# A change to a kernel

A Trainium2 kernel in raw Bass. Each change is traced through the code before it is run; then its result is given, and at the end why.

## The inputs

From the reference program:

~~~python
kernel_name = 'mk_adaln_d1_jaxref_r8_d6f58e'
~~~

The reference program's inputs, by name, type and shape:

~~~text
L0_attn_x: float32 [4, 512, 128]
L0_attn_w_qkv: float32 [384, 128]
L0_attn_b_qkv: float32 [384]
L0_attn_w_out: float32 [128, 128]
L0_attn_b_out: float32 [128]
L0_attn_q_gamma: float32 [16, 8]
L0_attn_k_gamma: float32 [16, 8]
L0_ffn_w_gate: float32 [352, 128]
L0_ffn_w_up: float32 [352, 128]
L0_ffn_w_down: float32 [128, 352]
L0_c: float32 [4, 128]
L0_wmod: float32 [128, 768]
~~~

## The kernel

This version passes the check below. Parts that the changes do not touch are left out, as marked.

~~~python
from contextlib import ExitStack
import numpy as np
import concourse.bass as bass
from concourse import mybir
F32 = mybir.dt.float32
BF16 = mybir.dt.bfloat16
I32 = mybir.dt.int32
ALU = mybir.AluOpType
ACT = mybir.ActivationFunctionType
AX = mybir.AxisListType
P = 128
QB = 16
LN_EPS = 1e-5
# ... lines 14 to 20 left out
LN1_STATS, LN1_RSTD, LN1_APPLY, X_TURN, X_MODULATE = 0, 1, 2, 3, 4
PROJECT = (5, 13)
# ... lines 23 to 33 stand in the diff
W_SCALE, W_ROUND, W_TURN, W_COPY = (25, 27, 29), (26, 28, 30), (8, 10, 12), (9, 11, 13)
def rope_tables(length, heads, dim):
    half = dim // 2
    inv = (1.0 / ROPE_THETA ** (np.arange(half, dtype=np.float32) / half)).astype(np.float32)
# ... lines 38 to 43 left out
def adaln_block(nc, x_in, w_qkv, b_qkv, w_out, b_out, q_gamma, k_gamma, w_gate, w_up, w_down, c_in, w_mod, out):
    B, L, C = x_in.shape
    H, D = q_gamma.shape
    I = w_gate.shape[0]
    T = L // P
    G = H // 4
    U = G * T
    NI = (I + P - 1) // P
# ... lines 52 to 57 stand in the diff
    MAX_ROW = SLOTS * D
    CONSTS = 7
    SCALE = 1.0 / float(np.sqrt(np.float32(D)))
    assert C == P and H * D == P and L == 512 and I % (2 * QB) == 0
    ctx = ExitStack()
    with ctx:
        def sb(name, shape, dt=F32):
            return ctx.enter_context(nc.sbuf_tensor(name, shape, dt))
        def psum(name, shape, dt=F32):
            return ctx.enter_context(nc.psum_tensor(name, shape, dt))
        def sem(name):
            return ctx.enter_context(nc.semaphore(name))
# ... lines 70 to 80 left out
        parts_dram = nc.dram_tensor("parts_scratch", (2, 3, D, H, L), BF16, kind="Internal").ap()
        x_sb = sb("x_sb", [P, B, T, C])
# ... lines 83 to 102 left out
        modb = sb("modb", [P, B, 4, C])
# ... lines 104 to 109 left out
        mv = sb("mv", [P, 2, T, 2])
        lnv = sb("lnv", [P, 2, T])
        rstd = sb("rstd", [P, 2, T])
# ... lines 113 to 121 left out
        q_stack = sb("q_stack", [K_ROWS, 2, H, L], BF16)
        k_stack = sb("k_stack", [K_ROWS, 2, H, L], BF16)
        v_sb = sb("v_sb", [P, 2, T * H, 32])
        probs = sb("probs", [P, 4, 2, L])
        oT = sb("oT", [P, L])
        den = sb("den", [P, T * 4])
        o_tok = sb("o_tok", [P, T, C])
# ... lines 129 to 135 stand in the diff
        h2 = n2[:, :, :].rearrange("p t c -> p (t c)")
        amax = sb("amax", [P, WQ // QB])
# ... lines 138 to 143 left out
        xq = h2
        xqT = sb("xqT", [P, L])
# ... lines 146 to 153 left out
        hq = sb("hq", [P, NI * P])
        hqT = sb("hqT", [P, NI, P])
        ffn_out = sb("ffn_out", [P, C])
        sc = psum("scores", [P, 2, 2, L])
        ps_o = psum("ps_o", [P, L])
        ps_p = psum("ps_p", [P, L])
        ps_t = psum("ps_t", [P, L])
# ... lines 161 to 177 left out
        s_ln2_stats, s_ln2_rstd = sem("ln2_stats_ready"), sem("ln2_rstd_ready")
# ... lines 179 to 182 left out
        s_t_full, s_t_free = sem("tail_bank_full"), sem("tail_bank_free")
# ... lines 184 to 193 left out
        s_pv = sem("pv_done")
        s_ot = sem("o_copied")
        s_xr = sem("residual_base_ready")
        s_x2 = sem("x2_ready")
        s_h2 = sem("h2_ready")
        s_qa = sem("quant_scaled")
        s_qb = sem("quant_rounded")
        s_sig_e, s_sig_c, s_sig = sem("sigmoid_exp_done"), sem("sigmoid_capped"), sem("sigmoid_done")
        s_hid = sem("hidden_ready")
        s_mx_full, s_mx_free = sem("max_scores_full"), sem("max_scores_free")
# ... lines 204 to 210 stand in the diff
        def parts_done(p, s, i=2):
            return 3 * (2 * p + s) + i + 1
# ... lines 213 to 216 left out
        def p_bank(p, i):
            if p == 0 and i in (K_USE, KSS_USE):
                return ps_o
            return ps_f if p == 0 and i == V_USE else ps_p
        def project_at(p, s):
# ... lines 222 to 266 stand in the diff
            return 3 + q_order[key]
        block = ctx.enter_context(nc.Block())
        @block.sync
        def _(sp):
            sp.dma_start(x_sb[:, 0], x_in[0].rearrange("(t p) c -> p t c", p=P)).then_inc(s_x[0], 16)
            sp.dma_start(ident[:, :], ident_dram).then_inc(s_w, 16)
            sp.dma_start(w_rows[:, 0:3, :], w_qkv.rearrange("(i p) c -> p i c", p=C)).then_inc(s_w, 16)
            sp.dma_start(w_rows[:, 3, :], w_out).then_inc(s_w, 16)
            sp.dma_start(cT[:, :], c_in.rearrange("b c -> c b"), allow_slow_non_contiguous=True).then_inc(s_small, 16)
            sp.dma_start(wmod, w_mod).then_inc(s_small, 16)
            sp.dma_start(bias_qk[:, :], b_qkv[0:2 * C].rearrange("(i c) -> c i", c=C),
                         allow_slow_non_contiguous=True).then_inc(s_tables, 16)
            sp.dma_start(cos[:, :], cos_dram).then_inc(s_tables, 16)
# ... lines 280 to 290 left out
            def load_ffn_weights():
# ... lines 292 to 294 left out
                for i, w in ((0, w_gate), (1, w_up)):
                    for n in range(NI):
                        rows = min(P, I - n * P)
                        at = (i * NI + n) * P
                        sp.dma_start(ffn_rows[0:rows, at:at + C], w[n * P:n * P + rows, :]).then_inc(s_fw, 16)
                sp.dma_start(ffn_rows[:, 2 * NI * P:2 * NI * P + I], w_down).then_inc(s_fw, 16)
            def store_parts(p, s):
# ... lines 302 to 312 left out
                src = parts_dram[s].rearrange("a d h n -> a d (h n)")
                for first, count, q_part in ((0, 3, 0), (3, 2, 1), (5, 1, 2)):
                    rows = stack[first * D:(first + count) * D, par].rearrange("r h n -> r (h n)")
                    if s:
                        sp.dma_start(rows, src[0:count].rearrange("a d m -> (a d) m")).then_inc(s_stack[par], 16)
                    else:
                        same = src[q_part].unsqueeze(0).broadcast_to([count, D, H * L])
                        sp.dma_start(rows, same).then_inc(s_stack[par], 16)
            def max_rows(b):
                sp.wait_ge(s_mx_parts, b + 1)
                for i in range(3):
                    row = q_stack[MAX_ROW + i:MAX_ROW + i + 1, b % 2].rearrange("o h (t n) -> o (h t) n", t=T)
# ... lines 325 to 331 stand in the diff
                    unsafe = sp.value_load(flag[0:1, 0:1], min_val=0, max_val=1)
                if 0 <= b < B:
                    with sp.If(unsafe > 0):
                        max_rows(b)
                for tick in range(2 * U):
                    for s in range(2):
                        if b + 1 < B and tick == project_at(b + 1, s) + PARTS:
# ... lines 339 to 350 stand in the diff
                if use:
                    pe.wait_ge(free, use)
# ... lines 353 to 360 left out
            pe.matmul(ps_p[:, B:2 * B], wmod[:, C:2 * C], sil[:, :], start=True, stop=True).then_inc(s_p_full, 1)
# ... lines 362 to 366 left out
            def ffn_weights(i):
                pe.wait_ge(s_qb, i + 1)
                bank(s_f_full, s_f_free, i)
                for n in range(NI):
                    at = (i * NI + n) * P
# ... lines 372 to 394 left out
            def values(p):
                if p:
                    pe.wait_ge(s_rms_read, 2 * p + 2)
                for t in range(T):
                    ins = pe.matmul(p_bank(p, V_USE)[:, t * P:(t + 1) * P], hT[:, t * P:(t + 1) * P], w_T[:, 2, :],
# ... lines 400 to 414 stand in the diff
                if b:
                    pe.wait_ge(s_exp, 2 * U * b)
                for h in range(H):
                    if H * b + h:
                        pe.wait_ge(s_mx_free, H * b + h)
                    for t in range(T):
                        ins = pe.matmul(sc[:, t // 2, t % 2, :], q_stack[0:MAX_ROW, b % 2, h, t * P:(t + 1) * P],
                                        k_stack[0:MAX_ROW, b % 2, h, :], start=True, stop=True)
                    ins.then_inc(s_mx_full, 1)
                pe.wait_ge(s_mx_free, H * (b + 1))
# ... lines 425 to 465 stand in the diff
                psum_bank, _, free, _, need = ffn_bank(f, key, t)
                if need:
# ... lines 468 to 475 stand in the diff
            def hq_turn(f, t):
                pe.wait_ge(s_qb, quant(f, t) + 1)
                out_bank = ffn_use(f, "h", t)
                for n in range(NI):
                    ins = pe.transpose(out_bank[:, n * P:(n + 1) * P], hq[:, n * P:(n + 1) * P], ident[:, :])
                ins.then_inc(s_f_full, 1)
            def down(f, t):
                pe.wait_ge(s_f_free, ffn_bank(f, "h", t)[3] + 1)
                out_bank = ffn_use(f, "d", t)
                for n in range(NI):
                    ins = pe.matmul(out_bank[:, 0:C], hqT[:, n, :], wd_T[:, n, :], start=(n == 0), stop=(n == NI - 1))
                ins.then_inc(s_f_full, 1)
            for b in range(-1, B + 2):
# ... lines 489 to 496 left out
                for tick in range(2 * U):
                    u, second = divmod(tick, 2)
                    if 0 <= b < B:
                        if not second and u + 1 < U:
                            scores(b, u + 1, 0)
# ... lines 502 to 510 stand in the diff
                        for s in range(2):
                            if tick == project_at(b + 1, s):
# ... lines 513 to 516 left out
                            values(b + 1)
                    if b == 0 and tick in MOD_ROWS:
# ... lines 519 to 541 stand in the diff
            def link(ins):
                nonlocal steps
                steps += 1
                ins.then_inc(s_act, 1)
                act.wait_ge(s_act, steps)
            act.preload_act_table_set("natural_log_exp_and_others")
            act.wait_ge(s_small, 32)
            act.activation(sil_e[:, :], cT[:, :], ACT.Exp, scale=-1.0).then_inc(s_sil_e, 1)
# ... lines 550 to 560 stand in the diff
                               scale=1.0 / D).then_inc(s_rms_read, 1)
                act.wait_ge(s_rms_read, 2 * p + s + 1)
                act.activation(rms_inv[:, s, :], rms_inv[:, s, :], ACT.Exp, scale=-0.5).then_inc(s_rms, 1)
            def softmax_exp(b, u, j):
                n = 2 * (U * b + u) + j
                act.wait_ge(s_sc, n + 1)
                if n >= 4:
                    act.wait_ge(s_pv, n // 2 - 1)
                act.activation(probs[:, n % 4], sc[:, j], ACT.Exp).then_inc(s_exp, 1)
            def copy_gate_up(f, t, half):
                psum_bank, full, free, n, _ = ffn_bank(f, f"g{half}", t)
                act.wait_ge(full, n + 1)
                if T * f + t >= 2 and half == 0:
                    act.wait_ge(s_hid, T * f + t - 1)
                act.activation(gu[:, t % 2, :, half * IH:(half + 1) * IH],
                               psum_bank[:, 0:2 * IH].rearrange("p (a n) -> p a n", a=2), ACT.Copy).then_inc(free, 1)
                if half:
                    act.wait_ge(free, n + 1)
                    act.activation(sig[:, t % 2], gu[:, t % 2, 0, :], ACT.Exp, scale=-1.0).then_inc(s_sig_e, 1)
            def sigmoid(f, t):
                act.wait_ge(s_sig_c, T * f + t + 1)
                link(act.activation(sig[:, t % 2], sig[:, t % 2], ACT.Ln, bias=1.0))
                act.activation(sig[:, t % 2], sig[:, t % 2], ACT.Exp, scale=-1.0).then_inc(s_sig, 1)
            for b in range(-1, B + 2):
                for n in range(2) if 0 <= b < B else ():
                    softmax_exp(b, 0, n)
                for tick in range(2 * U):
                    if 0 <= b < B and tick + 2 < 2 * U:
                        softmax_exp(b, tick // 2 + 1, tick % 2)
                    if b + 1 < B:
                        if tick == LN1_RSTD:
                            norm_rstd(0, b + 1)
                        for s in range(2):
                            if tick == project_at(b + 1, s) + RMS:
# ... lines 595 to 609 stand in the diff
            def link(ins):
                nonlocal steps
                steps += 1
                ins.then_inc(s_dve, 1)
                dve.wait_ge(s_dve, steps)
            dve.memset(q_stack[:, 0].rearrange("p h n -> p (h n)").bitcast(F32), 0.0).then_inc(s_q0, 1)
# ... lines 616 to 619 left out
            dve.tensor_tensor(sil[:, :], cT[:, :], sil_e[:, :], ALU.mult).then_inc(s_sil, 1)
# ... lines 621 to 630 left out
            dve.tensor_copy(w_T[:, :, :].rearrange("p i c -> p (i c)"), ps_p[:, :]).then_inc(s_w_T, 1)
            dve.wait_ge(s_p_full, 2)
            dve.tensor_copy(shift_a[:, :], ps_p[:, 0:B])
            dve.tensor_scalar(scale_a[:, :], ps_p[:, B:2 * B], 1.0, None, ALU.add).then_inc(s_mod_a, 1)
            dve.wait_ge(s_mod_a, 1)
            def score_bound():
                dve.wait_ge(s_const, 16 * CONSTS)
                link(dve.tensor_tensor(gam_rows[0:1, 0, :], gam_rows[0:1, 0, :], gam_rows[0:1, 1, :], ALU.mult))
                link(dve.tensor_reduce(bound[0:1, 0:1], gam_rows[0:1, 0, :], AX.X, ALU.max, apply_absolute_value=True))
# ... lines 640 to 650 stand in the diff
                dve.wait_ge(s_ln1_rstd, p + 1)
                for t in range(T):
                    ins = dve.tensor_scalar(xn[:, t, :], x_sb[:, p, t, :], mv[:, 0, t, 0:1], rstd[:, 0, t:t + 1],
                                            ALU.subtract, ALU.mult)
                ins.then_inc(s_xn, 1)
            def x_modulate(p):
                dve.wait_ge(s_p_full, p_use(p, XT_USE) + 1)
                dve.tensor_scalar(hT[:, :], ps_p[:, :], scale_a[:, p:p + 1], shift_a[:, p:p + 1],
                                  ALU.mult, ALU.add).then_inc(s_hT, 1)
# ... lines 660 to 672 left out
            def normalise(p, s):
# ... lines 674 to 676 left out
                if p and 2 * p + s > 2:
                    last = (p, 0) if s else (p - 1, 1)
# ... lines 679 to 684 left out
                ins = dve.tensor_tensor(rest[:, :], normed, parts[:, s, 0, :], ALU.subtract)
# ... lines 686 to 693 left out
            def values(p):
# ... lines 695 to 701 left out
                for t in range(T):
                    ins = dve.tensor_tensor(v_sb[:, p % 2, t * H:(t + 1) * H, 0:D],
# ... lines 704 to 720 left out
            def quant_scale(src, blocks, count):
                slot = count % 2
                if count >= 2:
                    dve.wait_ge(s_qb, count - 1)
                n = blocks * QB
                s3 = src.rearrange("p (b k) -> p b k", k=QB)
                wide = lambda a: a.unsqueeze(2).broadcast_to([P, blocks, QB])
                link(dve.tensor_reduce(amax[:, 0:blocks], s3, AX.X, ALU.max, apply_absolute_value=True))
                dve.tensor_scalar(bscale[:, slot, 0:blocks], amax[:, 0:blocks], 1.0 / 6.0, 1e-12, ALU.mult, ALU.max)
                link(dve.tensor_scalar(bshrunk[:, 0:blocks], amax[:, 0:blocks], TIE_DOWN / 6.0, 1e-12 * TIE_DOWN,
                                       ALU.mult, ALU.max))
                link(dve.reciprocal(brecip[:, 0:blocks], bshrunk[:, 0:blocks]))
                link(dve.tensor_tensor(qn[:, slot, 0:n].rearrange("p (b k) -> p b k", k=QB), s3,
                                       wide(brecip[:, 0:blocks]), ALU.mult))
                link(dve.tensor_scalar(qm[:, slot, 0:n].bitcast(I32), qn[:, slot, 0:n].bitcast(I32), EXP_MASK, None,
                                       ALU.bitwise_and))
                dve.tensor_scalar(qm[:, slot, 0:n], qm[:, slot, 0:n], 1.0, HALF_STEP, ALU.max, ALU.mult).then_inc(s_qa, 1)
# ... lines 738 to 748 left out
            def row_maxima(b):
# ... lines 750 to 756 left out
                dve.tensor_copy(max_turned[:, :], sc[0:H * T, 0, 0, 0:P]).then_inc(s_mx_step, 1)
# ... lines 758 to 762 left out
                dve.wait_ge(s_mx_step, 4 * b + 3)
                dve.tensor_copy(max_parts[:, 1, :], max_rest[:, :]).then_inc(s_mx_step, 1)
# ... lines 765 to 804 stand in the diff
            def hidden(f, t):
                dve.wait_ge(s_sig, T * f + t + 1)
                link(dve.tensor_tensor(hid[:, :], gu[:, t % 2, 0, :], sig[:, t % 2], ALU.mult))
                dve.tensor_tensor(hid[:, :], gu[:, t % 2, 1, :], hid[:, :], ALU.mult).then_inc(s_hid, 1)
                dve.wait_ge(s_hid, T * f + t + 1)
                quant_scale(hid[:, :], NH, quant(f, t))
            def copy_hq(f, t):
                psum_bank, full, free, n, _ = ffn_bank(f, "h", t)
                dve.wait_ge(full, n + 1)
                dve.tensor_copy(hqT[:, :, :].rearrange("p n c -> p (n c)"), psum_bank[:, 0:NI * P]).then_inc(free, 1)
            def gate_out(f, t):
                psum_bank, full, free, n, _ = ffn_bank(f, "d", t)
                dve.wait_ge(full, n + 1)
                if T * f + t:
                    dve.wait_ge(s_y, T * f + t)
                dve.tensor_tensor(ffn_out[:, :], psum_bank[:, 0:C], modb[:, f, 3, :], ALU.mult).then_inc(free, 1)
            for b in range(-1, B + 2):
# ... lines 822 to 824 left out
                if 0 <= b < B:
# ... lines 826 to 851 stand in the diff
                            x_modulate(p)
# ... lines 853 to 863 left out
                    if b == 0 and tick in W_SCALE:
# ... lines 865 to 891 stand in the diff
            def link(ins):
                nonlocal steps
                steps += 1
                ins.then_inc(s_pool, 1)
                pool.wait_ge(s_pool, steps)
# ... lines 897 to 902 left out
            pool.memset(flat(k_stack[32:64, 0]), TWO_ONES).then_inc(s_clear, 1)
# ... lines 904 to 916 left out
            def square(p, s):
# ... lines 918 to 920 left out
                pool.tensor_tensor(rot_sq[:, s, :], rot[:, s, :], rot[:, s, :], ALU.mult).then_inc(s_sq, 1)
# ... lines 922 to 926 left out
            def residual_base(p):
                if p == 0:
                    pool.wait_ge(s_mod, 1)
# ... lines 930 to 940 stand in the diff
                    pool.wait_ge(s_qb, count)
                pool.wait_ge(s_qa, count + 1)
                link(pool.tensor_tensor(qr[:, 0:n], qn[:, slot, 0:n], qm[:, slot, 0:n], ALU.add))
                link(pool.tensor_tensor(qr[:, 0:n], qr[:, 0:n], qm[:, slot, 0:n], ALU.subtract))
                pool.tensor_tensor(dst.rearrange("p (b k) -> p b k", k=QB), qr[:, 0:n].rearrange("p (b k) -> p b k", k=QB),
                                   bscale[:, slot, 0:blocks].unsqueeze(2).broadcast_to([P, blocks, QB]),
                                   ALU.mult).then_inc(s_qb, 1)
# ... lines 948 to 969 stand in the diff
                                square(b + 1, s)
# ... lines 971 to 999 left out
~~~

## The check

Each version is built for the chip and then run in the instruction-level simulator with its race detector on. The run must end, and the outputs must be finite and agree with the reference within bounds. A version can fail by a data race, a semaphore race, a deadlock, NaN or inf, wrong values, a read of memory that it has not written, or a refusal by the build. The simulator fills memory that was never written with NaN and refuses most reads of bytes that still belong to an earlier tile. The race detector takes semaphore waits and drains, with what follows from them, as order. Queue order serves between TensorE's matmuls and transposes, except in the row-tile case below; on another engine it does not order a compute instruction's write after an earlier compute instruction's read, whatever the distance. It also counts as data races, when nothing orders them, two engines on one PSUM bank and 32-partition quadrant, reads included; two matmuls from different row tiles of one tiling mode into one bank and quadrant; and two Pool instructions in which different Q7 cores both read or both write the same 16 partitions, the cores being counted from each operand's start partition. A wait on an engine's compute instruction covers its earlier compute instructions. Most reads of SBUF or PSUM bytes last written under another tensor's name are refused, padding included.

## Change 1, to the kernel above

~~~diff
--- before.py
+++ after.py
@@ -23,11 +23,12 @@
 FIRST_PROJECT = (5, 6)
 TERMS, SQUARE, SUM_SQUARES, RMS, NORMALISE, SPLIT, PARTS = 1, 2, 5, 6, 7, 9, 10
 VALUES, FIRST_VALUES, BOUND = 21, 7, 9
-TAIL_COPY, TAIL_TURN, TAIL_DIVIDE = 0, 1, 2
-CHANNELS_TURN, CHANNELS_COPY, PROJECT_OUT, GATE_A, RESIDUAL = 3, 4, 5, 6, 7
-LN2_STATS, LN2_RSTD, LN2_APPLY = 8, 9, 10
-XQ_SCALE, XQ_ROUND, XQ_TURN, XQ_COPY = 13, 15, 19, 20
-TILE_FIRST, TILE_PITCH, LATE_PITCH = 21, 8, 4
+COPY, TURN, DIVIDE, C_TURN, C_COPY, PROJECT_OUT, GATE_A, RESIDUAL = range(8)
+LN2_STATS, LN2_RSTD, LN2_APPLY, XQ_SCALE, XQ_ROUND, XQ_TURN, XQ_COPY, FIRST, PITCH = range(8, 17)
+WHOLE = (0, 1, 2, 3, 4, 5, 6, 7, 8, 9, 10, 13, 15, 20, 20, 22, 8)
+BEFORE_LAST = (0, 1, 2, 3, 4, 5, 6, 7, 8, 9, 10, 13, 15, 19, 20, 21, 4)
+HALF_1 = (0, 1, 2, 3, 4, 5, 6, 7, 8, 9, 10, 11, 12, 15, 16, 21, 4)
+HALF_2 = (0, 1, 2, 3, 4, 5, 6, 7, 8, 9, 10, 11, 12, 15, 16, 17, 4)
 GATE_UP, GU_COPY, CAP, SIGMOID, HIDDEN, ROUND = (0, 2), (1, 3), 4, 5, 6, 8
 H_TURN, H_COPY, DOWN, GATE_B, ADD, STORE = 12, 13, 14, 15, 16, 17
 MOD_ROWS, CLEAR_SECOND, MOD_FINISH, BASE_0 = (1, 3, 5, 7), 8, 11, 16
@@ -52,6 +53,7 @@
     IH = I // 2
     IL = I - (NI - 1) * P
     NX, NH = C // QB, I // QB
+    X2S = 3
     SLOTS = 6
     K_ROWS = 96
     STACK_LOADS = 2 * 3
@@ -129,7 +131,7 @@
         xr = sb("xr", [P, 2, T, C])
         attn_out = sb("attn_out", [P, T, C])
         o_cT = attn_out[:, :, :].rearrange("p t c -> p (t c)")
-        x2 = sb("x2", [P, 2, T, C])
+        x2 = sb("x2", [P, X2S, T, C])
         mod_t1, mod_t2 = x2[:, 0], x2[:, 1]
         WQ = T * C
         n2 = sb("n2", [P, T, C])
@@ -204,7 +206,7 @@
         s_mx_step = sem("max_split_step")
         s_mx_turned, s_mx_parts, s_mx_stored = sem("max_turned"), sem("max_parts_ready"), sem("max_rows_stored")
         s_y = sem("y_ready")
-        s_out = [sem(f"output_stored_{i}") for i in range(2)]
+        s_out = [sem(f"output_stored_{i}") for i in range(X2S)]
         P0, T0, F0 = 2, B, 3
         XT_USE, Q_USE, QSS_USE, K_USE, KSS_USE, V_USE = range(6)
         FIRST_ORDER = (XT_USE, Q_USE, K_USE, V_USE, QSS_USE, KSS_USE)
@@ -222,45 +224,53 @@
             return (PROJECT if p else FIRST_PROJECT)[s]
         def values_at(p):
             return VALUES if p else FIRST_VALUES
-        def tile_at(f, t):
-            return TILE_FIRST + (TILE_PITCH if f < B - 2 else LATE_PITCH) * t
-        def following(b, tick):
-            return [(f, 2 * U * (b - 1 - f) + tick) for f in (b - 2, b - 1) if 0 <= f < B]
+        jobs = [(b, 0, T) for b in range(B - 1)] + [(B - 1, 0, T // 2), (B - 1, T // 2, T // 2)]
+        J = len(jobs)
+        stages = [WHOLE] * (B - 2) + [BEFORE_LAST, HALF_1, HALF_2]
+        def units_done(j, g):
+            b, t0, nt = jobs[j]
+            return U * b + G * t0 + nt * (g + 1)
+        def groups_due(b, tick, stage):
+            return [(j, g) for j in range(J) for g in range(G)
+                    if 2 * U * b + tick - 2 * units_done(j, g) == stages[j][stage]]
+        def jobs_due(b, tick, stage):
+            return [j for j in range(J) if 2 * U * b + tick - 2 * units_done(j, G - 1) == stages[j][stage]]
+        def tiles_due(b, tick, after):
+            return [(f, t0 + i) for j, (f, t0, nt) in enumerate(jobs) for i in range(nt)
+                    if 2 * U * b + tick - 2 * units_done(j, G - 1) == stages[j][FIRST] + stages[j][PITCH] * i + after]
         t_order, f_order, g_order, q_order = {}, {}, {}, {}
         for b in range(B + 2):
             for tick in range(2 * U):
-                for g in range(G - 1):
-                    if b < B and tick == 2 * T * (g + 1) + TAIL_TURN:
-                        t_order[b, "g", g] = len(t_order)
-                for f, r in following(b, tick):
-                    for key, at in (((f, "g", G - 1), TAIL_TURN), ((f, "c"), CHANNELS_TURN), ((f, "p"), PROJECT_OUT),
-                                    ((f, "x"), XQ_TURN)):
-                        if r == at:
-                            t_order[key] = len(t_order)
-                    if r == XQ_SCALE:
-                        q_order[f, "x"] = len(q_order)
-                    for t in range(T):
-                        for key, at in (("g0", GATE_UP[0]), ("g1", GATE_UP[1]), ("h", H_TURN), ("d", DOWN)):
-                            if r == tile_at(f, t) + at:
-                                order = g_order if key[0] == "g" and f >= B - 2 else f_order
-                                order[f, key, t] = len(order)
-                        if r == tile_at(f, t) + HIDDEN:
-                            q_order[f, t] = len(q_order)
+                for j, g in groups_due(b, tick, TURN):
+                    t_order[j, "g", g] = len(t_order)
+                for key, stage in (("c", C_TURN), ("p", PROJECT_OUT), ("x", XQ_TURN)):
+                    for j in jobs_due(b, tick, stage):
+                        t_order[j, key] = len(t_order)
+                for j in jobs_due(b, tick, XQ_SCALE):
+                    q_order[j, "x"] = len(q_order)
+                for key, after in (("g0", GATE_UP[0]), ("g1", GATE_UP[1]), ("h", H_TURN), ("d", DOWN)):
+                    for f, t in tiles_due(b, tick, after):
+                        order = g_order if key[0] == "g" and f >= B - 2 else f_order
+                        order[f, key, t] = len(order)
+                for f, t in tiles_due(b, tick, HIDDEN):
+                    q_order[f, t] = len(q_order)
         def ffn_bank(f, key, t):
             gate = key[0] == "g" and f >= B - 2
             order, base = (g_order, 0) if gate else (f_order, F0)
             full, free = (s_g_full, s_g_free) if gate else (s_f_full, s_f_free)
             late = (sc[:, 0, 0], sc[:, 0, 1], sc[:, 1, 0], sc[:, 1, 1]) if gate else (ps_f[:, :], ps_o[:, :], ps_t[:, :])
-            def bank_of(f, k):
-                if f == B - 1:
+            def bank_of(f, t, k):
+                if f == B - 1 and t >= T // 2:
                     return k % len(late)
                 return len(late) if gate else 0
             n = order[f, key, t]
-            mine = bank_of(f, n)
-            before = [i for (g, _, _), i in order.items() if i < n and bank_of(g, i) == mine]
+            mine = bank_of(f, t, n)
+            before = [i for (g, _, u), i in order.items() if i < n and bank_of(g, u, i) == mine]
             need = base + 1 + max(before) if before else base
-            bank = ps_p[:, :] if gate and f < B - 1 else late[mine]
+            bank = ps_p[:, :] if mine == 4 else late[mine]
             return bank, full, free, base + n, need
+        def job_of(f, t):
+            return max(j for j in range(J) if jobs[j][0] == f and jobs[j][1] <= t)
         def t_use(*key):
             return T0 + t_order[key]
         def quant(*key):
@@ -325,7 +335,7 @@
                     sp.dma_start(row, max_parts[:, i, :]).then_inc(s_mx_stored, 16)
             def store_out(f, t):
                 sp.wait_ge(s_y, T * f + t + 1)
-                sp.dma_start(out[f, t * P:(t + 1) * P, :], x2[:, f % 2, t, :]).then_inc(s_out[f % 2], 16)
+                sp.dma_start(out[f, t * P:(t + 1) * P, :], x2[:, f % X2S, t, :]).then_inc(s_out[f % X2S], 16)
             for b in range(-1, B + 2):
                 if b == 0:
                     sp.wait_ge(s_flag, 1)
@@ -339,12 +349,10 @@
                             store_parts(b + 1, s)
                     if b == 0 and tick == CLEAR_SECOND + 1:
                         load_ffn_weights()
-                    for f, r in following(b, tick):
-                        for t in range(T):
-                            if r == tile_at(f, t) + STORE:
-                                store_out(f, t)
-            for i in range(2):
-                sp.wait_ge(s_out[i], 16 * T * ((B - i + 1) // 2))
+                    for f, t in tiles_due(b, tick, STORE):
+                        store_out(f, t)
+            for i in range(X2S):
+                sp.wait_ge(s_out[i], 16 * T * ((B - i + X2S - 1) // X2S))
         @block.tensor
         def _(pe):
             def bank(full, free, use):
@@ -400,15 +408,24 @@
                                     start=True, stop=True)
                 ins.then_inc(s_p_full, 1)
             def scores(b, u, j):
-                g, kt, n = u // T, u % T, 2 * (U * b + u) + j
+                n = 2 * (U * b + u) + j
                 if u == 0 and j == 0:
                     pe.wait_ge(s_stack[b % 2], 16 * STACK_LOADS * (b // 2 + 1))
                 if n >= 2:
                     pe.wait_ge(s_exp, n - 1)
-                for i in range(2):
-                    h = 4 * g + 2 * j + i
-                    ins = pe.matmul(sc[:, j, i, :], k_stack[:, b % 2, h, kt * P:(kt + 1) * P],
-                                    q_stack[:, b % 2, h, :], start=True, stop=True)
+                if b < B - 1:
+                    g, kt = u // T, u % T
+                    for i in range(2):
+                        h = 4 * g + 2 * j + i
+                        ins = pe.matmul(sc[:, j, i, :], k_stack[:, b % 2, h, kt * P:(kt + 1) * P],
+                                        q_stack[:, b % 2, h, :], start=True, stop=True)
+                else:
+                    half, g, kt = 2 * u // U, u * 2 // T % G, 2 * u % T + j
+                    for i in range(4):
+                        h, at = 4 * g + i, i % 2 * (L // 2)
+                        ins = pe.matmul(sc[:, j, i // 2, at:at + L // 2], k_stack[:, b % 2, h, kt * P:(kt + 1) * P],
+                                        q_stack[:, b % 2, h, half * (L // 2):(half + 1) * (L // 2)],
+                                        start=True, stop=True)
                 ins.then_inc(s_sc, 1)
             def row_maxima(b):
                 pe.wait_ge(s_stack[b % 2], 16 * STACK_LOADS * (b // 2 + 1))
@@ -425,41 +442,58 @@
                 pe.transpose(sc[0:H * T, 0, 0, 0:P], neg_max[:, :], ident[:, :]).then_inc(s_mx_turned, 1)
                 pe.wait_ge(s_mx_stored, 16 * 3 * (b + 1))
             def weigh_values(b, u):
-                g, kt, n = u // T, u % T, U * b + u
+                n = U * b + u
                 pe.wait_ge(s_exp, 2 * n + 2)
                 if u == 0:
                     pe.wait_ge(s_v, b + 1)
-                if kt == 0 and G * b + g:
-                    pe.wait_ge(s_ot, G * b + g)
-                for i in range(4):
-                    ins = pe.matmul(ps_o[32 * i:32 * i + 32, :], v_sb[:, b % 2, kt * H + 4 * g + i, :],
-                                    probs[:, (2 * n + i // 2) % 4, i % 2, :], start=(kt == 0), stop=(kt == T - 1))
+                if b < B - 1:
+                    g, kt = u // T, u % T
+                    if kt == 0 and G * b + g:
+                        pe.wait_ge(s_ot, G * b + g)
+                    for i in range(4):
+                        ins = pe.matmul(ps_o[32 * i:32 * i + 32, :], v_sb[:, b % 2, kt * H + 4 * g + i, :],
+                                        probs[:, (2 * n + i // 2) % 4, i % 2, :], start=(kt == 0), stop=(kt == T - 1))
+                else:
+                    half, g = 2 * u // U, u * 2 // T % G
+                    if 2 * u % T == 0:
+                        pe.wait_ge(s_ot, G * (b + half) + g)
+                    for j in range(2):
+                        kt = 2 * u % T + j
+                        for i in range(4):
+                            at = i % 2 * (L // 2)
+                            ins = pe.matmul(ps_o[32 * i:32 * i + 32, 0:L // 2],
+                                            v_sb[:, b % 2, kt * H + 4 * g + i, :],
+                                            probs[:, (2 * n + j) % 4, i // 2, at:at + L // 2],
+                                            start=(kt == 0), stop=(kt == T - 1))
                 ins.then_inc(s_pv, 1)
-            def group_turn(b, g):
-                if b == 0 and g == 0:
+            def group_turn(j, g):
+                if j == 0 and g == 0:
                     pe.wait_ge(s_const, 16 * CONSTS)
-                pe.wait_ge(s_ot, G * b + g + 1)
-                bank(s_t_full, s_t_free, t_use(b, "g", g))
+                pe.wait_ge(s_ot, G * j + g + 1)
+                bank(s_t_full, s_t_free, t_use(j, "g", g))
                 width = 4 * (D + 1)
-                for t in range(T):
+                for t in range(jobs[j][2]):
                     ins = pe.matmul(ps_t[:, t * width:(t + 1) * width], oT[:, t * P:(t + 1) * P], sel[:, :],
                                     start=True, stop=True)
                 ins.then_inc(s_t_full, 1)
-            def channels_turn(b):
-                bank(s_t_full, s_t_free, t_use(b, "c"))
-                for t in range(T):
+            def channels_turn(j):
+                _, t0, nt = jobs[j]
+                bank(s_t_full, s_t_free, t_use(j, "c"))
+                for t in range(t0, t0 + nt):
                     ins = pe.transpose(ps_t[:, t * P:(t + 1) * P], o_tok[:, t, :], ident[:, :])
                 ins.then_inc(s_t_full, 1)
-            def project_out(b):
-                bank(s_t_full, s_t_free, t_use(b, "p"))
-                for t in range(T):
+            def project_out(j):
+                _, t0, nt = jobs[j]
+                bank(s_t_full, s_t_free, t_use(j, "p"))
+                for t in range(t0, t0 + nt):
                     ins = pe.matmul(ps_t[:, t * P:(t + 1) * P], o_cT[:, t * P:(t + 1) * P], w_T[:, 3, :],
                                     start=True, stop=True)
                 ins.then_inc(s_t_full, 1)
-            def xq_turn(f):
-                pe.wait_ge(s_qb, quant(f, "x") + 1)
-                bank(s_t_full, s_t_free, t_use(f, "x"))
-                for t in range(T):
+            def xq_turn(j):
+                _, t0, nt = jobs[j]
+                pe.wait_ge(s_qb, quant(j, "x") + 1)
+                bank(s_t_full, s_t_free, t_use(j, "x"))
+                for t in range(t0, t0 + nt):
                     ins = pe.transpose(ps_t[:, t * P:(t + 1) * P], xq[:, t * C:(t + 1) * C], ident[:, :])
                 ins.then_inc(s_t_full, 1)
             def ffn_use(f, key, t):
@@ -468,8 +502,8 @@
                     pe.wait_ge(free, need)
                 return psum_bank
             def gate_up(f, t, half):
-                if t == 0 and half == 0:
-                    pe.wait_ge(s_t_free, t_use(f, "x") + 1)
+                if half == 0:
+                    pe.wait_ge(s_t_free, t_use(job_of(f, t), "x") + 1)
                 out_bank = ffn_use(f, f"g{half}", t)
                 pe.matmul(out_bank[:, 0:2 * IH], xqT[:, t * P:(t + 1) * P], wgu[:, half].rearrange("p a n -> p (a n)"),
                           start=True, stop=True).then_inc(ffn_bank(f, f"g{half}", t)[1], 1)
@@ -502,9 +536,8 @@
                             scores(b, u + 1, 1)
                         if second:
                             weigh_values(b, u)
-                        for g in range(G - 1):
-                            if tick == 2 * T * (g + 1) + TAIL_TURN:
-                                group_turn(b, g)
+                    for j, g in groups_due(b, tick, TURN):
+                        group_turn(j, g)
                     if b + 1 < B:
                         if tick == X_TURN:
                             x_turn(b + 1)
@@ -519,23 +552,16 @@
                         mod_rows(MOD_ROWS.index(tick))
                     if b == 1 and tick in W_TURN:
                         ffn_weights(W_TURN.index(tick))
-                    for f, r in following(b, tick):
-                        if r == TAIL_TURN:
-                            group_turn(f, G - 1)
-                        if r == CHANNELS_TURN:
-                            channels_turn(f)
-                        if r == PROJECT_OUT:
-                            project_out(f)
-                        if r == XQ_TURN:
-                            xq_turn(f)
-                        for t in range(T):
-                            for half in range(2):
-                                if r == tile_at(f, t) + GATE_UP[half]:
-                                    gate_up(f, t, half)
-                            if r == tile_at(f, t) + H_TURN:
-                                hq_turn(f, t)
-                            if r == tile_at(f, t) + DOWN:
-                                down(f, t)
+                    for stage, step in ((C_TURN, channels_turn), (PROJECT_OUT, project_out), (XQ_TURN, xq_turn)):
+                        for j in jobs_due(b, tick, stage):
+                            step(j)
+                    for half in range(2):
+                        for f, t in tiles_due(b, tick, GATE_UP[half]):
+                            gate_up(f, t, half)
+                    for f, t in tiles_due(b, tick, H_TURN):
+                        hq_turn(f, t)
+                    for f, t in tiles_due(b, tick, DOWN):
+                        down(f, t)
         @block.scalar
         def _(act):
             steps = 0
@@ -550,11 +576,11 @@
             def mod_copy(b):
                 act.wait_ge(s_t_full, b + 1)
                 act.activation(modb[:, b].rearrange("p a c -> p (a c)"), ps_t[:, :], ACT.Copy).then_inc(s_t_free, 1)
-            def norm_rstd(which, n):
+            def norm_rstd(which, n, t0=0, nt=T):
                 stats, ready = ((s_ln1_stats, s_ln1_rstd), (s_ln2_stats, s_ln2_rstd))[which]
                 act.wait_ge(stats, n + 1)
-                link(act.activation(lnv[:, which], mv[:, which, :, 1], ACT.Ln, bias=LN_EPS))
-                act.activation(rstd[:, which], lnv[:, which], ACT.Exp, scale=-0.5).then_inc(ready, 1)
+                link(act.activation(lnv[:, which, t0:t0 + nt], mv[:, which, t0:t0 + nt, 1], ACT.Ln, bias=LN_EPS))
+                act.activation(rstd[:, which, t0:t0 + nt], lnv[:, which, t0:t0 + nt], ACT.Exp, scale=-0.5).then_inc(ready, 1)
             def rms(p, s):
                 act.wait_ge(s_p_full, p_use(p, (QSS_USE, KSS_USE)[s]) + 1)
                 act.activation(rms_inv[:, s, :], p_bank(p, (QSS_USE, KSS_USE)[s])[:, :], ACT.Ln, bias=RMS_EPS,
@@ -595,15 +621,13 @@
                                 rms(b + 1, s)
                     if b == 0 and tick - 1 in MOD_ROWS:
                         mod_copy(MOD_ROWS.index(tick - 1))
-                    for f, r in following(b, tick):
-                        if r == LN2_RSTD:
-                            norm_rstd(1, f)
-                        for t in range(T):
-                            for half in range(2):
-                                if r == tile_at(f, t) + GU_COPY[half]:
-                                    copy_gate_up(f, t, half)
-                            if r == tile_at(f, t) + SIGMOID:
-                                sigmoid(f, t)
+                    for j in jobs_due(b, tick, LN2_RSTD):
+                        norm_rstd(1, j, *jobs[j][1:])
+                    for half in range(2):
+                        for f, t in tiles_due(b, tick, GU_COPY[half]):
+                            copy_gate_up(f, t, half)
+                    for f, t in tiles_due(b, tick, SIGMOID):
+                        sigmoid(f, t)
         @block.vector
         def _(dve):
             steps = 0
@@ -640,11 +664,11 @@
                 dve.tensor_scalar(flag[:, :], bound[0:1, 0:1], SAFE_SCORE / (D * SCALE), None,
                                   ALU.is_gt).then_inc(s_flag, 1)
                 link(dve.tensor_scalar(gam[:, 0:1], gam[:, 0:1], SCALE, None, ALU.mult))
-            def layer_stats(which, n, src):
-                for t in range(T):
+            def layer_stats(which, src, t0=0, nt=T):
+                for t in range(t0, t0 + nt):
                     ins = dve.bn_stats(st[:, which, t, :], src[:, t, :])
                 link(ins)
-                for t in range(T):
+                for t in range(t0, t0 + nt):
                     ins = dve.bn_aggr(mv[:, which, t, :], st[:, which, t, :])
                 ins.then_inc((s_ln1_stats, s_ln2_stats)[which], 1)
             def ln1_apply(p):
@@ -765,40 +789,60 @@
                 dve.wait_ge(s_mx_step, 4 * b + 4)
                 dve.tensor_tensor(max_parts[:, 2, :], max_rest[:, :], max_parts[:, 1, :],
                                   ALU.subtract).then_inc(s_mx_parts, 1)
-            def copy_o(b, g):
-                dve.wait_ge(s_pv, U * b + T * (g + 1))
-                if G * b + g:
-                    last = t_use(b, "g", g - 1) if g else t_use(b - 1, "g", G - 1)
+            def copy_o(j, g):
+                n = jobs[j][2] * P
+                dve.wait_ge(s_pv, units_done(j, g))
+                if G * j + g:
+                    last = t_use(j, "g", g - 1) if g else t_use(j - 1, "g", G - 1)
                     dve.wait_ge(s_t_full, last + 1)
-                dve.tensor_copy(oT[:, :], ps_o[:, :]).then_inc(s_ot, 1)
-            def divide(b, g):
-                dve.wait_ge(s_t_full, t_use(b, "g", g) + 1)
-                o = ps_t[:, 0:T * 4 * (D + 1)].rearrange("p (t j r) -> p t j r", t=T, j=4)
-                link(dve.reciprocal(den[:, :].rearrange("p (t j o) -> p t j o", t=T, o=1), o[:, :, :, D:D + 1]))
-                dst = o_tok[:, :, 4 * D * g:4 * D * (g + 1)].rearrange("p t (j d) -> p t j d", d=D)
-                wide = den[:, :].rearrange("p (t j o) -> p t j o", t=T, o=1).broadcast_to([P, T, 4, D])
-                dve.tensor_tensor(dst, o[:, :, :, 0:D], wide, ALU.mult).then_inc(s_t_free, 1)
-            def channels_copy(b):
-                dve.wait_ge(s_t_full, t_use(b, "c") + 1)
-                if b:
-                    dve.wait_ge(s_x2, b)
-                dve.tensor_copy(o_cT, ps_t[:, :]).then_inc(s_t_free, 1)
-            def gate_a(b):
-                dve.wait_ge(s_t_full, t_use(b, "p") + 1)
-                dve.tensor_tensor(attn_out[:, :, :], ps_t[:, :].rearrange("p (t c) -> p t c", t=T),
-                                  modb[:, b, 0, :].unsqueeze(1).broadcast_to([P, T, C]), ALU.mult).then_inc(s_t_free, 1)
-            def ln2_apply(f):
-                dve.wait_ge(s_ln2_rstd, f + 1)
-                if f:
-                    dve.wait_ge(s_t_full, t_use(f - 1, "x") + 1)
-                for t in range(T):
-                    ins = dve.scalar_tensor_tensor(n2[:, t, :], x2[:, f % 2, t, :], mv[:, 1, t, 0:1], modb[:, f, 2, :],
+                dve.tensor_copy(oT[:, 0:n], ps_o[:, 0:n]).then_inc(s_ot, 1)
+            def divide(j, g):
+                _, t0, nt = jobs[j]
+                dve.wait_ge(s_t_full, t_use(j, "g", g) + 1)
+                o = ps_t[:, 0:nt * 4 * (D + 1)].rearrange("p (t j r) -> p t j r", t=nt, j=4)
+                inverse = den[:, 0:nt * 4].rearrange("p (t j o) -> p t j o", t=nt, o=1)
+                link(dve.reciprocal(inverse, o[:, :, :, D:D + 1]))
+                dst = o_tok[:, t0:t0 + nt, 4 * D * g:4 * D * (g + 1)].rearrange("p t (j d) -> p t j d", d=D)
+                dve.tensor_tensor(dst, o[:, :, :, 0:D], inverse.broadcast_to([P, nt, 4, D]), ALU.mult).then_inc(s_t_free, 1)
+            def channels_copy(j):
+                _, t0, nt = jobs[j]
+                dve.wait_ge(s_t_full, t_use(j, "c") + 1)
+                if j:
+                    dve.wait_ge(s_x2, j)
+                at = slice(t0 * P, (t0 + nt) * P)
+                dve.tensor_copy(o_cT[:, at], ps_t[:, at]).then_inc(s_t_free, 1)
+            def gate_a(j):
+                b, t0, nt = jobs[j]
+                dve.wait_ge(s_t_full, t_use(j, "p") + 1)
+                at = slice(t0, t0 + nt)
+                dve.tensor_tensor(attn_out[:, at, :], ps_t[:, :].rearrange("p (t c) -> p t c", t=T)[:, at, :],
+                                  modb[:, b, 0, :].unsqueeze(1).broadcast_to([P, nt, C]), ALU.mult).then_inc(s_t_free, 1)
+            def ln2_stats(j):
+                b, t0, nt = jobs[j]
+                dve.wait_ge(s_x2, j + 1)
+                layer_stats(1, x2[:, b % X2S], t0, nt)
+            def ln2_apply(j):
+                b, t0, nt = jobs[j]
+                dve.wait_ge(s_ln2_rstd, j + 1)
+                if j:
+                    dve.wait_ge(s_t_full, t_use(j - 1, "x") + 1)
+                for t in range(t0, t0 + nt):
+                    ins = dve.scalar_tensor_tensor(n2[:, t, :], x2[:, b % X2S, t, :], mv[:, 1, t, 0:1], modb[:, b, 2, :],
                                                    ALU.subtract, ALU.mult)
                 link(ins)
-                for t in range(T):
-                    ins = dve.scalar_tensor_tensor(n2[:, t, :], n2[:, t, :], rstd[:, 1, t:t + 1], modb[:, f, 1, :],
+                for t in range(t0, t0 + nt):
+                    ins = dve.scalar_tensor_tensor(n2[:, t, :], n2[:, t, :], rstd[:, 1, t:t + 1], modb[:, b, 1, :],
                                                    ALU.mult, ALU.add)
                 ins.then_inc(s_h2, 1)
+            def xq_scale(j):
+                _, t0, nt = jobs[j]
+                dve.wait_ge(s_h2, j + 1)
+                quant_scale(h2[:, t0 * C:(t0 + nt) * C], nt * NX, quant(j, "x"))
+            def xq_copy(j):
+                _, t0, nt = jobs[j]
+                dve.wait_ge(s_t_full, t_use(j, "x") + 1)
+                at = slice(t0 * P, (t0 + nt) * P)
+                dve.tensor_copy(xqT[:, at], ps_t[:, at]).then_inc(s_t_free, 1)
             def cap(f, t):
                 dve.wait_ge(s_sig_e, T * f + t + 1)
                 dve.tensor_scalar(sig[:, t % 2], sig[:, t % 2], SIG_CAP, None, ALU.min).then_inc(s_sig_c, 1)
@@ -826,26 +870,20 @@
                     with dve.If(unsafe > 0):
                         row_maxima(b)
                 for tick in range(2 * U):
-                    if 0 <= b < B:
-                        for g in range(G - 1):
-                            if tick == 2 * T * (g + 1) + TAIL_COPY:
-                                copy_o(b, g)
-                            if tick == 2 * T * (g + 1) + TAIL_DIVIDE:
-                                divide(b, g)
-                    for f, r in following(b, tick):
-                        if r == TAIL_COPY:
-                            copy_o(f, G - 1)
-                        if r == TAIL_DIVIDE:
-                            divide(f, G - 1)
-                        if r == CHANNELS_COPY:
-                            channels_copy(f)
-                        if r == GATE_A:
-                            gate_a(f)
+                    for stage, step in ((COPY, copy_o), (DIVIDE, divide)):
+                        for j, g in groups_due(b, tick, stage):
+                            step(j, g)
+                    for stage, step in ((C_COPY, channels_copy), (GATE_A, gate_a), (XQ_COPY, xq_copy)):
+                        for j in jobs_due(b, tick, stage):
+                            step(j)
+                    for after, step in ((H_COPY, copy_hq), (GATE_B, gate_out), (CAP, cap)):
+                        for f, t in tiles_due(b, tick, after):
+                            step(f, t)
                     if b + 1 < B:
                         p = b + 1
                         if tick == LN1_STATS and p:
                             dve.wait_ge(s_x[p], 16)
-                            layer_stats(0, p, x_sb[:, p])
+                            layer_stats(0, x_sb[:, p])
                         if tick == LN1_APPLY:
                             ln1_apply(p)
                         if tick == X_MODULATE:
@@ -865,27 +903,11 @@
                         ffn_weight_scale(W_SCALE.index(tick))
                     if b == 1 and tick in W_COPY:
                         ffn_weight_copy(W_COPY.index(tick))
-                    for f, r in following(b, tick):
-                        if r == LN2_STATS:
-                            dve.wait_ge(s_x2, f + 1)
-                            layer_stats(1, f, x2[:, f % 2])
-                        if r == LN2_APPLY:
-                            ln2_apply(f)
-                        if r == XQ_SCALE:
-                            dve.wait_ge(s_h2, f + 1)
-                            quant_scale(h2, T * NX, quant(f, "x"))
-                        if r == XQ_COPY:
-                            dve.wait_ge(s_t_full, t_use(f, "x") + 1)
-                            dve.tensor_copy(xqT[:, :], ps_t[:, :]).then_inc(s_t_free, 1)
-                        for t in range(T):
-                            if r == tile_at(f, t) + CAP:
-                                cap(f, t)
-                            if r == tile_at(f, t) + HIDDEN:
-                                hidden(f, t)
-                            if r == tile_at(f, t) + H_COPY:
-                                copy_hq(f, t)
-                            if r == tile_at(f, t) + GATE_B:
-                                gate_out(f, t)
+                    for stage, step in ((LN2_STATS, ln2_stats), (LN2_APPLY, ln2_apply), (XQ_SCALE, xq_scale)):
+                        for j in jobs_due(b, tick, stage):
+                            step(j)
+                    for f, t in tiles_due(b, tick, HIDDEN):
+                        hidden(f, t)
         @block.gpsimd
         def _(pool):
             steps = 0
@@ -930,11 +952,14 @@
                 pool.wait_ge(s_x[p], 16)
                 link(pool.tensor_tensor(xr[:, p % 2], x_sb[:, p], gate_bo[:, p, :].unsqueeze(1).broadcast_to([P, T, C]),
                                         ALU.add))
-            def residual(b):
-                if b >= 2:
-                    pool.wait_ge(s_out[b % 2], 16 * T * (b // 2))
-                pool.wait_ge(s_t_free, t_use(b, "p") + 1)
-                pool.tensor_tensor(x2[:, b % 2], attn_out[:, :, :], xr[:, b % 2], ALU.add).then_inc(s_x2, 1)
+            def residual(j):
+                b, t0, nt = jobs[j]
+                if b >= X2S:
+                    pool.wait_ge(s_out[b % X2S], 16 * T * (b // X2S))
+                pool.wait_ge(s_t_free, t_use(j, "p") + 1)
+                at = slice(t0, t0 + nt)
+                pool.tensor_tensor(x2[:, b % X2S, at, :], attn_out[:, at, :], xr[:, b % 2, at, :],
+                                   ALU.add).then_inc(s_x2, 1)
             def quant_round(dst, blocks, count):
                 n, slot = blocks * QB, count % 2
                 if count:
@@ -948,22 +973,21 @@
             def add_residual(f, t):
                 _, _, free, n, _ = ffn_bank(f, "d", t)
                 pool.wait_ge(free, n + 1)
-                pool.tensor_tensor(x2[:, f % 2, t, :], ffn_out[:, :], x2[:, f % 2, t, :], ALU.add).then_inc(s_y, 1)
+                pool.tensor_tensor(x2[:, f % X2S, t, :], ffn_out[:, :], x2[:, f % X2S, t, :], ALU.add).then_inc(s_y, 1)
             for b in range(-1, B + 2):
                 for tick in range(2 * U):
-                    for f, r in following(b, tick):
-                        if r == RESIDUAL:
-                            residual(f)
-                        if r == XQ_ROUND:
-                            quant_round(xq, T * NX, quant(f, "x"))
-                        for t in range(T):
-                            if r == tile_at(f, t) + ROUND:
-                                if T * f + t:
-                                    last = ffn_bank(f, "h", t - 1) if t else ffn_bank(f - 1, "h", T - 1)
-                                    pool.wait_ge(last[1], last[3] + 1)
-                                quant_round(hq[:, 0:I], NH, quant(f, t))
-                            if r == tile_at(f, t) + ADD:
-                                add_residual(f, t)
+                    for j in jobs_due(b, tick, RESIDUAL):
+                        residual(j)
+                    for j in jobs_due(b, tick, XQ_ROUND):
+                        _, t0, nt = jobs[j]
+                        quant_round(xq[:, t0 * C:(t0 + nt) * C], nt * NX, quant(j, "x"))
+                    for f, t in tiles_due(b, tick, ROUND):
+                        if T * f + t:
+                            last = ffn_bank(f, "h", t - 1) if t else ffn_bank(f - 1, "h", T - 1)
+                            pool.wait_ge(last[1], last[3] + 1)
+                        quant_round(hq[:, 0:I], NH, quant(f, t))
+                    for f, t in tiles_due(b, tick, ADD):
+                        add_residual(f, t)
                     if b + 1 < B:
                         for s in range(2):
                             if tick == project_at(b + 1, s) + SQUARE:
~~~

### Trace

1. The hunks in order.
   - Constants: `TAIL_*` and `tile_at` give way to four stage tuples.
   - `X2S = 3`: `x2` and `s_out` get three slots.
   - Orders: jobs, `units_done`, `*_due`, new `t_order`/`f_order`/`g_order`/`q_order`, `bank_of` with `t`, `job_of`.
   - SP: stores and final waits.
   - PE: `scores` and `weigh_values` gain a half-query form for the last batch; `group_turn` to `xq_turn` go by job.
   - ACT: `norm_rstd` on tile ranges.
   - DVE: `layer_stats` loses `n`; steps by job; loop reordered.
   - Pool: `residual`, rounds and adds by job.

2. Sizes. `H, D = q_gamma.shape` is [16, 8], so D=8, H=16, G=4, U=16, 32 ticks per batch; `VALUES = 21` is then a tick below 2U, and `MAX_ROW = SLOTS * D` leaves three rows inside 96. The four `MOD_ROWS` feeding `modb[:, b]` give B=4. Then `jobs` = (0,0,4), (1,0,4), (2,0,4), (3,0,2), (3,2,2), and `stages` has 2+1+2 = 5 entries. `range(8, 17)` gives nine values for nine names; each tuple has 17 entries.

3. Global ticks. The ends of jobs (2·`units_done` at g=3) are 32, 64, 96, 112, 128. The last store is 128+17+4+17 = 166, below 192, so nothing is cut off. Half groups end at 100, 104, 108, 112 and 116, 120, 124, 128.

4. Half form of attention. u=0: half 0, g 0, kt 0 and 1. u=7: half 0, g 3, kt 2 and 3. u=8: half 1, g 0. `sc[:, j, i // 2, at:at+256]` fills both banks of j, one `start=True, stop=True` matmul per region, so clearing bits harms no open sum. `probs[:, (2 * n + j) % 4, i // 2, at:...]` matches `probs[:, n % 4]`. In `ps_o` each head has its own quadrant, starts at kt 0 and stops at kt 3. The wait `s_ot >= G * (b + half) + g` equals G·j+g copies for jobs 3 and 4. Closed.

5. `oT` and `o_tok`. `copy_o` waits `s_pv >= units_done(j, g)` and the previous group's turn. For (4,0), that is the turn of (3,3), tick 113, copy at 116. `divide(3,0)` at 102 writes `o_tok` after DVE already waited job 2's channels turn in `channels_copy(2)` (tick 100). `den` is rewritten only after the next turn, which itself waited `s_t_free`. Closed.

6. Do `ps_t` uses agree across engines? Tick 101: PE runs group_turn(3,0), then project_out(2); `t_order` puts groups before "p". Tick 102 on DVE: divide first; gate_a(2) follows at 102. Tick 115: channels_turn(3), then xq_turn(2); DVE at 116 does C_COPY then XQ_COPY. Tick 117: group_turn(4,0), then project_out(3); DVE at 118 divides, then gates. PE stands in project_out at 117 until DVE's divide at 118; DVE at 117 needs only `gate_out(1,2)`, whose `down` was issued at 116. No cycle. In WHOLE, XQ_TURN and XQ_COPY share tick 20: DVE waits for PE in the same tick, and xq_turn waits only on the round at 15 and earlier frees. Closed.

7. `q_order` against Pool order, with lags of 2 for tiles and whole jobs but 1 for half jobs. Can a half round overtake a tile? It would need a hidden one tick before XQ_SCALE. Job 3 scales at 123 and rounds at 124; hidden of batch 2 falls on 123, 127, 131, 135, the previous one (batch 1) on 116. At 123 both orders put "x" first; rounds 124, then 125. Job 4: scale 139, round 140; hidden(3,0) 139, round 141; (2,3) is 135, round 137. Job 2: hidden(1,2) 108 before 109, rounds 110 before 111. Closed, though by a narrow margin.

8. `xqT` partial overwrite. xq_copy(3) at 128 writes columns 0 to 255, while batch 2's tiles 2 and 3 still read columns 256 to 511. Tiles 0 and 1 were read by 123; cap(2,1) at 125 waits `s_sig_e`, which ACT raises after waiting for that gate bank. xq_copy(4) at 144 follows cap(2,3) at 133. xq_copy(1) at 84 follows cap(0,3) at 82. `gate_up` waits for its own job's copy. Closed.

9. FFN banks. `g_order`: batch 2 takes 0 to 7, (3,0) and (3,1) take 8 to 11, all `ps_p`; 12 to 15 take the four `sc` banks with need 0. Is `sc` drained? The last weigh_values waited `s_exp >= 128` on PE itself, before tick 145. `ps_p` before use 0: weigh_values(3,0) waited `s_v >= 4`. `f_order` has 16+16+8+4 uses before the late ones, so 44 to 47 go to `ps_t`, `ps_f`, `ps_o`, `ps_t`. `ps_t` is drained, since gate_up(3,2) waits xq_copy(4); `ps_o` by group_turn(4,3) waiting `s_ot >= 20`; use 47 needs use 44 freed. All these frees come from DVE in order, so no count is met by another engine. The Trainium skill makes two engines in one bank and quadrant a collision; each handover has a wait. Closed.

10. `hq`, `hqT`, `gu`, `ffn_out`. ROUND(3,0) at 141 waits hq_turn(2,3), also 141. hqT is rewritten after the previous `gate_out` waited its `down`. `s_hid`, `s_y` and `s_sig` count T·f+t, and tiles run in that order (hidden 135 then 139; add 145 then 149). Closed.

11. `x2`. residual(3) and residual(4) wait `s_out[0] >= 16*4*1`, all stores of batch 0; batch 3's stores cannot raise it earlier. Final waits: (4-0+2)//3 = 2 gives 128, and 1 gives 64 for slots 1 and 2; all match. `mod_t1`, `mod_t2` still alias slots 0 and 1. The growth is 2 KiB per partition; the total cannot be formed.

12. `attn_out`, `n2`, statistics. channels_copy(j) waits `s_x2 >= j`. ln2_apply(j) waits job j-1's turn. norm_rstd(3) rewrites `rstd` after `s_ln2_stats`, issued behind a DVE link that covers the earlier ln2_apply. `xr[:, 1]` is read by both halves, with no later base. Closed.

13. `layer_stats` lost an argument. The printed calls match it. Batch 0's statistics are on left-out lines, so a stale call cannot be excluded there; the verdict does not rest on it.

14. Weighing up: nothing printed fails. The riskiest new access is xq_copy(3) writing half of `xqT` while batch 2's later tiles still use it; cap's `dve.wait_ge(s_sig_e, T * f + t + 1)` closes it. The remaining doubt is in unseen lines and narrow tick orders. The forecast is a pass.

Verdict before the run: it passes the check (chance of passing: 84 in 100).

### Result

The version passed the check.

## Why change 1 passed

A near version deadlocked:

~~~text
DeadlockException: Deadlock detected!
simulate(): machine quiescent with 22 timeline(s) still parked — deadlock:
  core 0 I-1900: parked on SemWait { wait: SyncWait { sync_type: semaphore, id: 136, ant_name: Some("gate_bank_free"), wait_mode: sem_ge_imm, wait_value: Some(8), wait_reg: None }, receive_overhead_ns: 29 }
  core 0 I-233: parked on SemWait { wait: SyncWait { sync_type: semaphore, id: 164, ant_name: Some("y_ready"), wait_mode: sem_ge_imm, wait_value: Some(9), wait_reg: None }, receive_overhead_ns: 0 }
[cut]
~~~

From that version to this one:

~~~diff
--- before.py
+++ after.py
@@ -28,5 +28,5 @@
 WHOLE = (0, 1, 2, 3, 4, 5, 6, 7, 8, 9, 10, 13, 15, 20, 20, 22, 8)
 BEFORE_LAST = (0, 1, 2, 3, 4, 5, 6, 7, 8, 9, 10, 13, 15, 19, 20, 21, 4)
-HALF_1 = (0, 1, 2, 3, 4, 5, 6, 7, 8, 9, 10, 11, 12, 15, 16, 17, 4)
+HALF_1 = (0, 1, 2, 3, 4, 5, 6, 7, 8, 9, 10, 11, 12, 15, 16, 21, 4)
 HALF_2 = (0, 1, 2, 3, 4, 5, 6, 7, 8, 9, 10, 11, 12, 15, 16, 17, 4)
 GATE_UP, GU_COPY, CAP, SIGMOID, HIDDEN, ROUND = (0, 2), (1, 3), 4, 5, 6, 8
~~~

`gu` has two slots, so `copy_gate_up` waits for the tile two places earlier: `act.wait_ge(s_hid, T * f + t - 1)`. That wait sits on ACT, which also issues the `sigmoid` that `hidden` needs. In each tick ACT issues its copies before its sigmoids. The rule, from the code: the earlier sigmoid must fall in an earlier tick.

Tile (2,3) starts at tick 129. With HALF_1's `FIRST` at 17, (3,0) also starts at 129 (112+17). At 130 ACT reaches the copy for (3,0), wanting `s_hid >= 11`, so `hidden(2,2)`. That waits `s_sig >= 11`, and `sigmoid(2,2)` is due at 130 behind the copy: a cycle.

The gate order was then (2,3) g0 = 6, (3,0) g0 = 7, (2,3) g1 = 8, so use 8 in `ps_p` waits `gate_bank_free >= 8`. That matches I-1900, likely `gate_up(2,3,1)`. DVE stops in `hidden(2,2)`, before `gate_out(2,0)` at 132, so likely `store_out(2,0)` holds I-233 at `y_ready >= 9`. The cut message does not print the ACT or DVE waits.

With 21, (3,0) starts at 133 and copies at 134; `sigmoid(2,2)` at 130 and `hidden(2,2)` at 131 come first.

On a chip. No chip run of this version is shown, and a pass in the simulator leaves that open.

The trace in hindsight. Step 10 decided nearest: it listed `gu` and found "hidden 135 then 139", the spacing of 4 that keeps the version alive. It never tested `copy_gate_up`'s `s_hid` wait against the sigmoid later on the same ACT queue, so the real risk was closed only in part.

Step 9 is false in "All these frees come from DVE in order": the gate-bank frees come from ACT's `copy_gate_up`, and so do the `f_order` frees of the gate uses of batches 0 and 1; the `h` and `d` frees in `f_order` come from DVE. The bank and use numbers recount correctly.

Step 14 ranked `xq_copy(3)` riskiest; the near run points to the (2,3) and (3,0) spacing. Step 13 rested on left-out lines; the pass settles its doubt about a stale `layer_stats` call, and the space total left open in step 11.

To carry over. When a change moves tile start ticks in a hand-scheduled pipeline, check each slot-reuse wait against work queued later on the same engine: here the sigmoid of the tile two places earlier must be issued before the copy that waits for its `hidden`.
